# A change to a kernel

A Trainium2 kernel in raw Bass. Each change is traced through the code before it is run; then its result is given, and at the end why.

## The inputs

From the reference program:

~~~python
kernel_name = 'mk_conv_preact_d2_conv_nchw384_r4_29048f'
_drawn_inputs = setup_inputs
def setup_inputs(seed: int=0):
    np.random.seed(seed)
    _w = jnp.asarray
    def _rec_inputs():
        import jax
        import jax.numpy as jnp
        _gk = jax.random.key(seed)
        x = -0.0002221 + 1 * jax.random.normal(jax.random.fold_in(_gk, 1), (4, 96, 32, 32), jnp.float32)
        return x
    x = _rec_inputs()
    def _L0_conv_setup():
        import jax, jax.numpy as jnp
        import numpy as np
        NUM_HEADS = 8
        EPS = 1e-12
        def _l2norm(t):
            n = jnp.sqrt(jnp.sum(t * t, axis=-1, keepdims=True))
            return t / jnp.maximum(n, EPS)
        key = jax.random.key(seed)
        ks = jax.random.split(key, 4)
        c = 96
        x = jax.random.normal(ks[0], (4, c, 32, 32), dtype=jnp.float32)
        qkv_w = jax.random.normal(ks[1], (3 * c, c), dtype=jnp.float32) * (1.0 / np.sqrt(c))
        proj_w = jax.random.normal(ks[2], (c, c), dtype=jnp.float32) * (1.0 / np.sqrt(c))
        proj_b = jax.random.normal(ks[3], (c,), dtype=jnp.float32) * 0.01
        temperature = jnp.ones((NUM_HEADS, 1, 1), dtype=jnp.float32)
        return {'x': x, 'qkv_w': qkv_w, 'proj_w': proj_w, 'proj_b': proj_b, 'temperature': temperature}
    _L0_conv_all = _L0_conv_setup()
    _L0_conv_in = {k: v for k, v in _L0_conv_all.items() if k in ('qkv_w', 'proj_w', 'proj_b', 'temperature')}
    del _L0_conv_all
    def _L1_conv_setup():
        import jax, jax.numpy as jnp
        import numpy as np
        B, DIM, H, W = (2, 96, 64, 64)
        HID = DIM * 1
        P = 8
        key = jax.random.key(seed)
        k0, k1, k2, k3, k4 = jax.random.split(key, 5)
        x = jax.random.normal(k0, (B, DIM, H, W), jnp.float32)
        fft_filter = jax.random.normal(k1, (HID, P, P // 2 + 1), jnp.float32)
        w_in = jax.random.normal(k2, (HID, DIM), jnp.float32) * (1.0 / np.sqrt(DIM))
        w_dw = jax.random.normal(k3, (HID, 1, 3, 3), jnp.float32) * (1.0 / 3.0)
        w_out = jax.random.normal(k4, (DIM, HID // 2), jnp.float32) * (1.0 / np.sqrt(HID // 2))
        return {'x': x, 'fft_filter': fft_filter, 'w_in': w_in, 'w_dw': w_dw, 'w_out': w_out}
    _L1_conv_all = _L1_conv_setup()
    _L1_conv_in = {k: v for k, v in _L1_conv_all.items() if k in ('fft_filter', 'w_in', 'w_dw', 'w_out')}
    del _L1_conv_all
    return {'x': x, 'L0_conv_qkv_w': _L0_conv_in['qkv_w'], 'L0_conv_proj_w': _L0_conv_in['proj_w'], 'L0_conv_proj_b': _L0_conv_in['proj_b'], 'L0_conv_temperature': _L0_conv_in['temperature'], 'L1_conv_fft_filter': _L1_conv_in['fft_filter'], 'L1_conv_w_in': _L1_conv_in['w_in'], 'L1_conv_w_dw': _L1_conv_in['w_dw'], 'L1_conv_w_out': _L1_conv_in['w_out']}
def setup_inputs(seed=0):
    import zlib
    import numpy as np
    out = dict(_drawn_inputs(seed))
    spreads = {'L0_conv_temperature': (1.0, 0.6)}
    factors = {'L0_conv_proj_b': 6.22}
    for name, (base, spread) in spreads.items():
        noise = np.random.default_rng([zlib.crc32(name.encode()), seed]).standard_normal(out[name].shape)
        drawn = base * np.exp(spread * noise) if base else spread * noise
        out[name] = jnp.asarray(drawn.astype(out[name].dtype))
    for name, factor in factors.items():
        out[name] = (out[name] * factor).astype(out[name].dtype)
    return out
~~~

## The kernel

This version passes the check below. Parts that the changes do not touch are left out, as marked.

~~~python
import math
from contextlib import ExitStack
import numpy as np
import concourse.bass as bass
from concourse import mybir
ALU = mybir.AluOpType
ACT = mybir.ActivationFunctionType
AX = mybir.AxisListType
# ... lines 9 to 14 stand in the diff
EPS = 1e-5
L2_EPS = 1e-12
P = 8
FREQ = P * P
HALF = PIX // 2
STRIP = 128
STRIPS = HALF // STRIP
GATED = C // 2
# ... lines 23 to 29 stand in the diff
MASKED = -1e30
def frequencies():
    own = [(0, 0), (0, 4), (4, 0), (4, 4)]
    pairs = [(ky, kx) for kx in (1, 2, 3) for ky in range(P)] + [(ky, kx) for kx in (0, 4) for ky in (1, 2, 3)]
    return own, pairs
def basis():
    own, pairs = frequencies()
    y, x = np.meshgrid(np.arange(P), np.arange(P), indexing="ij")
    waves, back = [], []
# ... lines 39 to 45 left out
    return np.stack([w.ravel() for w in waves], 1), np.array(back)
def both_patches(block):
    out = np.zeros((2 * FREQ, 2 * FREQ), np.float32)
    out[:FREQ, :FREQ] = block
    out[FREQ:, FREQ:] = block
    return out
def filter_selection():
    own, pairs = frequencies()
    keys = own + [k for k in pairs for _ in range(2)]
    out = np.zeros((P * (P // 2 + 1), 2 * FREQ), np.float32)
    for f, (ky, kx) in enumerate(keys):
        for row in {ky, (-ky) % P} if kx in (0, 4) else {ky}:
# ... lines 58 to 114 stand in the diff
GELU_STEPS = [s for s in ACT_ORDER if s[0] == "gelu"]
GATE_STEPS = [s for s in DVE_ORDER if s[0] == "gate"]
def last_tap(b, h, t=TAPS - 1):
# ... lines 118 to 163 stand in the diff
        LM = sb("LM", [C, B, C])
# ... lines 165 to 199 stand in the diff
        bt_sum, bt_set = sem("bt_sum"), sem("bt_set")
        a_full, a_free = sem("a_full"), sem("a_free")
        v_full, v_free = sem("v_full"), sem("v_free")
        conv_sum, tap_set = sem("conv_sum"), sem("tap_set")
        gelu_set, gate_set = sem("gelu_set"), sem("gate_set")
        stored = sem("stored")
# ... lines 206 to 214 stand in the diff
                    _, b, h = step
                    sp.wait_ge(a_free, through(A_STEPS, step))
                    sp.dma_start(out[b][:, HALF * h:HALF * (h + 1)],
                                 X[:, b, HALF * h:HALF * (h + 1)]).then_inc(stored, 16)
            sp.wait_ge(stored, 16 * 2 * B)
        @block.gpsimd
# ... lines 221 to 227 stand in the diff
            nc.gpsimd.memset(PAD[:, :, 1:H + 1, 0::PW - 1], 0.0).then_inc(pool_set, 1)
            pool.wait_ge(pool_set, 2)
            nc.gpsimd.tensor_tensor(WARM[:, 1:2], ONES[0:1, 0:1], POWER[0:1, 0:1], ALU.pow)
            for step in DVE_ORDER:
                b = step[1]
                if step[0] == "var":
                    pool.wait_ge(var_set, b + 1)
                    nc.gpsimd.tensor_tensor(col(b, RSTD), col(b, VAR), POWER[:, 0:1], ALU.pow).then_inc(rstd_set, 1)
                elif step[0] == "logits":
                    pool.wait_ge(norm_set, b + 1)
                    nc.gpsimd.tensor_tensor(RN[:, b, :], NRM[:, b, :], POWER[:], ALU.pow).then_inc(rnorm_set, 1)
                elif step[0] == "group":
                    pool.wait_ge(var2_set, b + 1)
# ... lines 241 to 286 stand in the diff
                                         accum_out=col(b, SUM)).then_inc(exp_set, 1)
                elif step[0] == "gelu":
                    h = step[2]
                    act.wait_ge(tap_set, through(TAP_STEPS, last_tap(b, h)))
                    part = slice(HALF * h, HALF * (h + 1))
                    nc.scalar.activation(GE[:, b, part], ACC[GELU_AT:LANES, b, part], ACT.Gelu).then_inc(gelu_set, 1)
        @block.vector
        def _(dve):
            done = [0]
            def then(ins):
                done[0] += 1
                ins.then_inc(v_done, 1)
                dve.wait_ge(v_done, done[0])
            v = nc.vector
# ... lines 301 to 348 stand in the diff
                                    ALU.max).then_inc(norm_set, 1)
                elif name == "scale":
# ... lines 351 to 399 stand in the diff
                    if b == 0 and h == 0:
                        dve.wait_ge(filter_set, 1)
                    zs = Z[:, b, STRIPS * h:STRIPS * (h + 1), :]
                    for first, at in ((0, 0), (GATED, GELU_AT)):
                        ins = v.tensor_tensor(
                            zs[:, :, at:at + GATED],
                            VB[(n - 1) % 2][:, 0:STRIPS * C].rearrange("p (s c) -> p s c", c=C)[
                                :, :, first:first + GATED],
                            FREAL[:, first:first + GATED].unsqueeze(1).broadcast_to([2 * FREQ, STRIPS, GATED]),
                            ALU.mult)
                    ins.then_inc(v_free, 1)
                elif name == "tap":
                    t, part = step[2:]
                    rows = H // PARTS[b]
                    y = rows * part
                    acc = ACC[:, b, W * y:W * (y + rows)].rearrange("c (y x) -> c y x", x=W)
                    if t == PE_TAPS[b]:
                        dve.wait_ge(conv_sum, through(CONV_STEPS, ("conv", b, part if PARTS[b] == 2 else 1)))
                        before = (CV[0:LANES, part, :] if PARTS[b] == 2 else
                                  CV[0:LANES, :, :].rearrange("c h n -> c (h n)")).rearrange(
                                      "c (y x) -> c y x", x=W)
                    else:
# ... lines 422 to 428 stand in the diff
                    dve.wait_ge(gelu_set, through(GELU_STEPS, ("gelu", b, h)))
                    part = slice(HALF * h, HALF * (h + 1))
                    v.tensor_tensor(GT[:, b, part], GE[:, b, part], ACC[0:GATED, b, part],
                                    ALU.mult).then_inc(gate_set, 1)
        @block.tensor
        def _(pe):
            def mm(o, lhsT, rhs, start=True, stop=True):
                return nc.tensor.matmul(o, lhsT, rhs, start=start, stop=stop)
            ident = CST[0:C, K_IDENT:K_IDENT + C]
            group = CST[0:C, K_GROUP:K_GROUP + C]
# ... lines 439 to 506 stand in the diff
                elif name == "attend":
                    pe.wait_ge(attn_set, b + 1)
# ... lines 509 to 531 stand in the diff
                    pe.wait_ge(a_free, through(A_STEPS, ("spec", b, h)))
                    pe.wait_ge(filter_set, 1)
                    if n > 2:
                        pe.wait_ge(v_free, n - 2)
                    for s in range(STRIPS):
                        at = HALF * h + STRIP * s
                        ins = mm(VB[(n - 1) % 2][:, C * s:C * (s + 1)], XF[:, b, at:at + STRIP], BT[:, b, :])
                    ins.then_inc(v_full, 1)
                elif name == "conv":
                    h = step[2]
# ... lines 542 to 548 stand in the diff
                    for t in range(PE_TAPS[b]):
                        dy, dx = divmod(t, 3)
                        ins = mm(CV[0:LANES, h, :], DIAG[:, t, :],
                                 PAD[:, b, ROWS * h + dy:ROWS * (h + 1) + dy, dx:dx + W],
                                 start=(t == 0), stop=(t == PE_TAPS[b] - 1))
                    ins.then_inc(conv_sum, 1)
def kernel(**inputs):
    import concourse.bacc as bacc
# ... lines 557 to 581 stand in the diff
    args = [nc.dram_tensor(k, v.shape, mybir.dt.from_np(v.dtype), kind="ExternalInput").ap()
            for k, v in arrays.items()]
    out = nc.dram_tensor("out", [B, C, PIX], F32, kind="ExternalOutput").ap()
    build(nc, *args, out)
    r = run_bass_kernel_spmd(nc, [arrays], core_ids=[0])
    got = np.asarray(r.results[0]["out"])
    return got.reshape(B, C, 2, STRIPS, ROWS, P).transpose(0, 1, 2, 4, 3, 5).reshape(B, C, H, W)
~~~

## The check

Each version is built for the chip and then run in the instruction-level simulator with its race detector on. The run must end, and the outputs must be finite and agree with the reference within bounds. A version can fail by a data race, a semaphore race, a deadlock, NaN or inf, wrong values, a read of memory that it has not written, or a refusal by the build. The simulator fills memory that was never written with NaN and refuses most reads of bytes that still belong to an earlier tile.

## Change 1, to the kernel above

~~~diff
--- before.py
+++ after.py
@@ -9,6 +9,7 @@
 F32 = mybir.dt.float32
 B, C, H, W = 4, 96, 32, 32
 PIX = H * W
+C1 = C + 1
 HEADS = 8
 HD = C // HEADS
 GROUP = C // 32
@@ -23,7 +24,7 @@
 GELU_AT = 64
 LANES = GELU_AT + GATED
 TAPS = 9
-PE_TAPS = (2, 2, 3, 3)
+PE_TAPS = (2, 2, 2, 3)
 PARTS = (1, 1, 1, 2)
 PW = W + 2
 ROWS = H // 2
@@ -58,57 +59,57 @@
             share = 0.5 if kx in (0, 4) and ky not in (0, 4) else 1.0
             out[row * (P // 2 + 1) + kx, f] = out[row * (P // 2 + 1) + kx, FREQ + f] = share
     return out
-K_IDENT, K_GROUP, K_MASK, K_DFT, K_BACK, K_SEL = 0, 112, 208, 304, 432, 560
-K_EARLY = 208
+K_GROUP, K_DFT, K_IDENT = 0, 96, 224
+K_EARLY = 336
+K_MASK, K_BACK, K_SEL = 336, 432, 560
 K_ALL = 688
+W_QK, W_V, W_VT, W_PROJ, W_IN, W_IDENT, W_BIAS, W_TEMP = 0, 192, 288, 384, 480, 576, 672, 673
+W_ALL = 674
+L_FILTER, L_OUT, L_DW = 0, 96, 192
+L_ALL = 192 + TAPS
 def constants():
     waves, back = basis()
     out = np.zeros((128, K_ALL), np.float32)
     out[:LANES, K_IDENT:K_IDENT + LANES] = np.eye(LANES)
-    out[:C, K_GROUP:K_GROUP + C] = np.kron(np.eye(C // GROUP), np.full((GROUP, GROUP), 1 / GROUP))
+    out[:C, K_GROUP:K_GROUP + C] = np.kron(np.eye(C // GROUP), np.full((GROUP, GROUP), 1 / (GROUP * PIX)))
     out[:C, K_MASK:K_MASK + C] = MASKED * (1 - np.kron(np.eye(HEADS), np.ones((HD, HD))))
     out[:, K_DFT:K_DFT + 128] = both_patches(waves)
     out[:, K_BACK:K_BACK + 128] = both_patches((waves * back).T)
     out[:P * (P // 2 + 1), K_SEL:K_SEL + 128] = filter_selection()
     return out
-def unit_spectrum():
-    out = np.zeros((1, B * PIX), np.float32)
-    out[0, ::FREQ] = FREQ
-    return out
 def steps(text):
     return [(w.split(".")[0], *map(int, w.split(".")[1:])) for w in text.split()]
 PE_ORDER = steps("""
-    stats.0 stats.1 turn.0.0 turn.0.1 setup.0 stats.2 turn.1.0 turn.1.1 gram.0 gram.1 project.0 turn.2.0
-    project.1 logits.0 turn.2.1 logits.1 stats.3 spec.0.0 softmax.0 gram.2 softmax.1 spec.0.1 attend.0
-    turn.3.0 mix.0 attend.1 turn.3.1 second.0 mix.1 spec.1.0 square.0 second.1 spec.1.1 group.0 square.1
-    gram.3 group.1 fold.0 spec.2.0 project.2 filter.0.0 logits.2 fold.1 filter.0.1 project.3 back.0.0
-    back.0.1 logits.3 softmax.2 filter.1.0 filter.1.1 softmax.3 conv.0.0 attend.2 conv.0.1 mix.2
-    spec.2.1 back.1.0 second.2 attend.3 back.1.1 square.2 spec.3.0 conv.1.0 group.2 spec.3.1 mix.3
-    conv.1.1 fold.2 second.3 filter.2.0 filter.2.1 square.3 back.2.0 group.3 back.2.1 conv.2.0 conv.2.1
-    fold.3 final.0.0 filter.3.0 filter.3.1 back.3.0 back.3.1 conv.3.0 conv.3.1 final.0.1 final.1.0
-    final.1.1 final.2.0 final.2.1 final.3.0 final.3.1
+    gram.0 spec.0.0 stats.0 gram.1 shift.0 spec.0.1 project.0 stats.1 spec.1.0 logits.0 gram.2 shift.1
+    softmax.0 setup.0 stats.2 gram.3 attend.0 project.1 spec.1.1 logits.1 mix.0 stats.3 spec.2.0
+    second.0 softmax.1 spec.2.1 square.0 spec.3.0 group.0 attend.1 spec.3.1 mix.1 fold.0 second.1
+    shift.2 square.1 filter.0.0 project.2 group.1 filter.0.1 logits.2 back.0.0 back.0.1 fold.1 softmax.2
+    shift.3 filter.1.0 project.3 attend.2 filter.1.1 logits.3 mix.2 conv.0.0 second.2 softmax.3 conv.0.1
+    square.2 attend.3 back.1.0 back.1.1 mix.3 group.2 conv.1.0 conv.1.1 second.3 fold.2 filter.2.0
+    filter.2.1 square.3 back.2.0 group.3 back.2.1 conv.2.0 conv.2.1 fold.3 filter.3.0 filter.3.1
+    back.3.0 back.3.1 conv.3.0 conv.3.1 final.0.0 final.0.1 final.1.0 final.1.1 final.2.0 final.2.1
+    final.3.0 final.3.1
 """)
 ACT_ORDER = steps("""
-    norm.0 norm.1 turn.0.0 turn.0.1 turn.1.0 turn.1.1 norm.2 turn.2.0 turn.2.1 spec.0.0 softmax.0 norm.3
-    softmax.1 spec.0.1 turn.3.0 turn.3.1 spec.1.0 spec.1.1 spec.2.0 back.0.0 back.0.1 softmax.2
-    softmax.3 spec.2.1 back.1.0 back.1.1 spec.3.0 spec.3.1 gelu.0.0 gelu.0.1 back.2.0 back.2.1 gelu.1.0
-    gelu.1.1 final.0.0 back.3.0 back.3.1 gelu.2.0 gelu.2.1 final.0.1 final.1.0 gelu.3.0 final.1.1
-    final.2.0 final.2.1 gelu.3.1 final.3.0 final.3.1
+    spec.0.0 spec.0.1 spec.1.0 softmax.0 spec.1.1 spec.2.0 softmax.1 spec.2.1 spec.3.0 spec.3.1 back.0.0
+    back.0.1 softmax.2 softmax.3 back.1.0 back.1.1 back.2.0 gelu.0.0 back.2.1 gelu.0.1 back.3.0 back.3.1
+    gelu.1.0 gelu.1.1 final.0.0 final.0.1 gelu.2.0 gelu.2.1 final.1.0 final.1.1 final.2.0 gelu.3.0
+    final.2.1 final.3.0 gelu.3.1 final.3.1
 """)
 DVE_ORDER = steps("""
-    half.0 stats.0 half.1 var.0 stats.1 norm.0 var.1 half.2 norm.1 half.3 stats.2 stats.3 var.2 setup.0
-    norm.2 gram.0 gram.1 project.0 project.1 logits.0 logits.1 scale.0 var.3 scale.1 softmax.0 norm.3
-    attend.0 softmax.1 gram.2 q1.0 attend.1 mix.0 q1.1 second.0 mix.1 square.0 second.1 group.0 square.1
-    weigh.0 gram.3 group.1 fold.0 weigh.1 project.2 filter.0.0 fold.1 logits.2 filter.0.1 scale.2
-    project.3 logits.3 softmax.2 scale.3 filter.1.0 attend.2 filter.1.1 softmax.3 q1.2 attend.3
-    tap.0.2.0 mix.2 tap.0.3.0 second.2 tap.0.4.0 square.2 q1.3 tap.0.5.0 group.2 tap.0.6.0 mix.3 weigh.2
-    tap.0.7.0 fold.2 second.3 tap.0.8.0 filter.2.0 tap.1.2.0 square.3 filter.2.1 tap.1.3.0 tap.1.4.0
-    group.3 tap.1.5.0 weigh.3 tap.1.6.0 gate.0.0 tap.1.7.0 fold.3 tap.1.8.0 tap.2.3.0 filter.3.0
-    tap.2.4.0 filter.3.1 tap.2.5.0 gate.0.1 tap.2.6.0 gate.1.0 tap.2.7.0 gate.1.1 tap.2.8.0 tap.3.3.0
-    tap.3.4.0 gate.2.0 tap.3.5.0 gate.2.1 tap.3.6.0 tap.3.7.0 tap.3.8.0 tap.3.3.1 tap.3.4.1 gate.3.0
-    tap.3.5.1 tap.3.6.1 tap.3.7.1 tap.3.8.1 gate.3.1
+    gram.0 var.0 norm.0 gram.1 shift.0 project.0 var.1 logits.0 norm.1 scale.0 gram.2 softmax.0 var.2
+    shift.1 attend.0 norm.2 setup.0 project.1 q1.0 gram.3 logits.1 mix.0 scale.1 var.3 second.0
+    softmax.1 norm.3 square.0 attend.1 group.0 q1.1 weigh.0 mix.1 fold.0 second.1 shift.2 square.1
+    filter.0.0 project.2 group.1 filter.0.1 logits.2 weigh.1 scale.2 fold.1 softmax.2 shift.3 attend.2
+    project.3 q1.2 filter.1.0 logits.3 filter.1.1 mix.2 scale.3 second.2 softmax.3 attend.3 tap.0.2.0
+    q1.3 square.2 tap.0.3.0 group.2 tap.0.4.0 mix.3 tap.0.5.0 weigh.2 tap.0.6.0 fold.2 second.3
+    tap.0.7.0 filter.2.0 filter.2.1 square.3 tap.0.8.0 tap.1.2.0 group.3 tap.1.3.0 weigh.3 tap.1.4.0
+    tap.1.5.0 fold.3 tap.1.6.0 filter.3.0 tap.1.7.0 filter.3.1 tap.1.8.0 tap.2.2.0 tap.2.3.0 tap.2.4.0
+    tap.2.5.0 gate.0.0 tap.2.6.0 gate.0.1 tap.2.7.0 gate.1.0 tap.2.8.0 tap.3.3.0 gate.1.1 tap.3.4.0
+    tap.3.5.0 gate.2.0 tap.3.6.0 gate.2.1 tap.3.7.0 tap.3.8.0 tap.3.3.1 tap.3.4.1 gate.3.0 tap.3.5.1
+    tap.3.6.1 tap.3.7.1 tap.3.8.1 gate.3.1
 """)
-A_STEPS = [s for s in PE_ORDER if s[0] in ("turn", "spec", "back", "final")]
+A_STEPS = [s for s in PE_ORDER if s[0] in ("spec", "back", "final")]
 V_STEPS = [s for s in PE_ORDER if s[0] == "filter"]
 TAP_STEPS = [s for s in DVE_ORDER if s[0] == "tap"]
 CONV_STEPS = [s for s in PE_ORDER if s[0] == "conv"]
@@ -118,46 +119,36 @@
     return ("tap", b, t, h if PARTS[b] == 2 else 0)
 def through(steps, step):
     return steps.index(step) + 1
-def build(nc, x, wqkT, wv, projT, proj_b, temp, filt, w_inT, w_outT, w_dw, consts, unit, out):
+def build(nc, x, xT, consts, weights, late, out):
     with ExitStack() as ctx:
         def sb(name, shape):
             return ctx.enter_context(nc.sbuf_tensor(name, shape, F32))
         def sem(name):
             return ctx.enter_context(nc.semaphore(name))
         X = sb("X", [C, B, PIX])
-        XN = sb("XN", [C, B, PIX])
-        XNT = sb("XNT", [STRIP, B, 2 * STRIPS, C])
-        XF = sb("XF", [C + 1, B, PIX])
+        XT = sb("XT", [STRIP, B, 2 * STRIPS, C1])
+        XF = sb("XF", [C1, B, PIX])
         Z = sb("Z", [STRIP, B, 2 * STRIPS, LANES])
         PAD = sb("PAD", [LANES, B, H + 2, PW])
         ACC = sb("ACC", [LANES, B, PIX])
         GE = sb("GE", [GATED, B, PIX])
         GT = sb("GT", [GATED, B, PIX])
         CST = sb("CST", [128, K_ALL])
-        WQK = sb("WQK", [C, 2 * C])
-        WV = sb("WV", [C, C])
-        PRJ = sb("PRJ", [C, C])
-        WIN = sb("WIN", [C, C])
-        WOUT = sb("WOUT", [GATED, C])
-        FLT = sb("FLT", [P * (P // 2 + 1), C])
+        WTS = sb("WTS", [C1, W_ALL])
+        LATE = sb("LATE", [128, L_ALL])
         FREAL = sb("FREAL", [2 * FREQ, C])
-        DW = sb("DW", [LANES, TAPS])
         DIAG = sb("DIAG", [LANES, max(PE_TAPS), LANES])
-        PB = sb("PB", [C, 1])
-        TEMP = sb("TEMP", [C, 1])
-        ONES = sb("ONES", [C, 1])
-        MEANW = sb("MEANW", [C, 1])
+        ONES = sb("ONES", [C1, 1])
         POWER = sb("POWER", [C, 2])
         WARM = sb("WARM", [1, 2])
-        BN = sb("BN", [C, B, 2, 6])
-        MV = sb("MV", [C, B, 2])
-        SG = sb("SG", [C, B, 1])
-        ST = sb("ST", [C, B, 16])
-        NEGVAR, VAR, RSTD, STD, SHIFT, MEANXN, BIAS, RQ, NMAX, SUM, RSUM, TT, NV2, V2E, R2 = (
-            range(15))
-        G = sb("G", [C, B, C])
-        TK = sb("TK", [C, B, C])
-        QQ = sb("QQ", [C, B, 2 * C])
+        ST = sb("ST", [C1, B, 12])
+        NEGMEAN, NEGVAR, VAR, RSTD, SHIFT, BIAS, RQ, NMAX, SUM, RSUM, V2E, R2 = range(12)
+        G = sb("G", [C1, B, C1 + 1])
+        DUMP = sb("DUMP", [C, C])
+        WA = sb("WA", [C1, B, 2 * C])
+        U = sb("U", [C, B, 1])
+        TK = sb("TK", [C1, B, C])
+        QQ = sb("QQ", [C1, B, 2 * C])
         NRM = sb("NRM", [C, B, 2])
         RN = sb("RN", [C, B, 2])
         KL = sb("KL", [C, B, C])
@@ -165,35 +156,36 @@
         PR = sb("PR", [C, B, C])
         PJ = sb("PJ", [C, B, C])
         Q1 = sb("Q1", [C, B, C])
-        A = sb("A", [C, B, C + 1])
-        AT = sb("AT", [C, B, C])
-        AGA = sb("AGA", [C, B, C])
+        M = sb("M", [C, B, C1])
+        AT = sb("AT", [C1, B, C])
+        AGA = sb("AGA", [C1, B, C])
         S2 = sb("S2", [C, B, 2])
-        WI = sb("WI", [C, B, C])
-        BT = sb("BT", [C + 1, B, C])
+        V2 = sb("V2", [C, B, 1])
+        WI = sb("WI", [C1, B, C])
+        BT = sb("BT", [C1, B, C])
         def col(b, which):
-            return ST[:, b, which:which + 1]
+            return ST[0:C, b, which:which + 1]
         CH = [ctx.enter_context(nc.psum_tensor(f"CH{i}", [128, 512], F32)) for i in range(2)]
         AB = [ctx.enter_context(nc.psum_tensor(f"AB{i}", [128, 512], F32)) for i in range(2)]
         VB = [ctx.enter_context(nc.psum_tensor(f"VB{i}", [128, 512], F32)) for i in range(2)]
         CV = ctx.enter_context(nc.psum_tensor("CV", [128, 2, 512], F32))
         x_in = [sem(f"x_in{b}") for b in range(B)]
+        xt_in = [sem(f"xt_in{b}") for b in range(B)]
         early_in, weights_in, late_in = sem("early_in"), sem("weights_in"), sem("late_in")
         pool_set = sem("pool_set")
         diag_set, filter_sum, filter_set = sem("diag_set"), sem("filter_sum"), sem("filter_set")
         v_done = sem("v_done")
-        half_set, other_half_set = sem("half_set"), sem("other_half_set")
-        stats_set, group_mean = sem("stats_set"), sem("group_mean")
-        sg_set = sem("sg_set")
-        shift_set, std_set, bias_set = sem("shift_set"), sem("std_set"), sem("bias_set")
-        var_set, rstd_set, xn_set, mean_set = sem("var_set"), sem("rstd_set"), sem("xn_set"), sem("mean_set")
-        gram_sum, gram_set = sem("gram_sum"), sem("gram_set")
+        gram_sum, gram_set, diagonal_set = sem("gram_sum"), sem("gram_set"), sem("diagonal_set")
+        group_mean, negmean_set = sem("group_mean"), sem("negmean_set")
+        var_set, rstd_set, shift_set = sem("var_set"), sem("rstd_set"), sem("shift_set")
+        scaled_set, shift_sum, wa_set, u_set = sem("scaled_set"), sem("shift_sum"), sem("wa_set"), sem("u_set")
         qk_sum, qk_set, logit_sum = sem("qk_sum"), sem("qk_set"), sem("logit_sum")
         norm_set, rnorm_set, logit_set = sem("norm_set"), sem("rnorm_set"), sem("logit_set")
         kl_set, turned_sum = sem("kl_set"), sem("turned_sum")
         rq_set = sem("rq_set")
         exp_set, attn_set = sem("exp_set"), sem("attn_set")
-        q1_sum, q1_set, m_sum, a_set = sem("q1_sum"), sem("q1_set"), sem("m_sum"), sem("a_set")
+        q1_sum, q1_set, m_sum = sem("q1_sum"), sem("q1_set"), sem("m_sum")
+        at_set, m_set, bias_set = sem("at_set"), sem("m_set"), sem("bias_set")
         ag_sum, aga_set, square_sum, s2_set = sem("ag_sum"), sem("aga_set"), sem("square_sum"), sem("s2_set")
         group2_sum, var2_set, rstd2_set, wi_set = sem("group2_sum"), sem("var2_set"), sem("rstd2_set"), sem("wi_set")
         column_set = sem("column_set")
@@ -206,9 +198,10 @@
         block = ctx.enter_context(nc.Block())
         @block.sync
         def _(sp):
-            sp.dma_start(X[:, 0, :], x[0]).then_inc(x_in[0], 16)
-            sp.dma_start(CST[:, 0:K_EARLY], consts[:, 0:K_EARLY]).then_inc(early_in, 16)
+            sp.dma_start(XT[:, 0], xT[0]).then_inc(xt_in[0], 16)
             for b in range(1, B):
+                sp.dma_start(XT[:, b], xT[b]).then_inc(xt_in[b], 16)
+            for b in range(B):
                 sp.dma_start(X[:, b, :], x[b]).then_inc(x_in[b], 16)
             for step in ACT_ORDER:
                 if step[0] == "final":
@@ -221,7 +214,11 @@
         def _(pool):
             nc.gpsimd.memset(POWER[:], -0.5).then_inc(pool_set, 1)
             nc.gpsimd.memset(ONES[:], 1.0).then_inc(pool_set, 1)
-            nc.gpsimd.memset(MEANW[:], 1.0 / PIX).then_inc(pool_set, 1)
+            pool.wait_ge(pool_set, 2)
+            nc.gpsimd.memset(ST[C:C1, :, RSTD:RSTD + 1], 1.0).then_inc(pool_set, 1)
+            pool.wait_ge(pool_set, 3)
+            nc.gpsimd.memset(WI[C:C1, :, :], 0.0).then_inc(pool_set, 1)
+            pool.wait_ge(pool_set, 4)
             nc.gpsimd.memset(Z[:, :, :, GATED:GELU_AT].rearrange("p b s z -> p (b s) z"),
                              0.0).then_inc(pool_set, 1)
             nc.gpsimd.memset(PAD[:, :, 0::H + 1, :], 0.0).then_inc(pool_set, 1)
@@ -241,46 +238,33 @@
                     nc.gpsimd.tensor_tensor(col(b, R2), col(b, V2E), POWER[:, 0:1], ALU.pow).then_inc(rstd2_set, 1)
         @block.scalar
         def _(act):
-            act.dma_start(WQK[:], wqkT).then_inc(weights_in, 16)
-            act.dma_start(WV[:], wv).then_inc(weights_in, 16)
-            act.dma_start(PRJ[:], projT).then_inc(weights_in, 16)
-            act.dma_start(PB[:], proj_b).then_inc(weights_in, 16)
-            act.dma_start(TEMP[:], temp).then_inc(weights_in, 16)
-            act.dma_start(WIN[:], w_inT).then_inc(weights_in, 16)
+            act.dma_start(CST[:, 0:K_EARLY], consts[:, 0:K_EARLY]).then_inc(early_in, 16)
+            act.dma_start(WTS[:], weights).then_inc(weights_in, 16)
             act.dma_start(CST[:, K_EARLY:K_ALL], consts[:, K_EARLY:K_ALL]).then_inc(late_in, 16)
-            act.dma_start(FLT[:], filt).then_inc(late_in, 16)
-            act.dma_start(DW[:], w_dw).then_inc(late_in, 16)
-            act.dma_start(WOUT[:], w_outT).then_inc(late_in, 16)
-            act.dma_start(XF[C:C + 1, :, :].rearrange("p b n -> p (b n)"), unit).then_inc(late_in, 16)
+            act.dma_start(LATE[:], late).then_inc(late_in, 16)
             act.wait_ge(pool_set, 1)
             nc.scalar.activation(WARM[:, 0:1], POWER[0:1, 0:1], ACT.Exp)
             n = 0
             for step in ACT_ORDER:
                 b = step[1]
-                if step[0] in ("turn", "spec", "back", "final"):
+                if step[0] in ("spec", "back", "final"):
                     h = step[2]
                     bank = AB[n % 2]
                     n += 1
                     act.wait_ge(a_full, n)
                     bias, func = 0.0, ACT.Copy
-                    if step[0] == "turn":
-                        dst = XNT[:, b, STRIPS * h:STRIPS * (h + 1), :]
-                        src = bank[:, 0:STRIPS * C].rearrange("p (s c) -> p s c", c=C)
-                    elif step[0] == "spec":
-                        dst, src = XF[0:C, b, HALF * h:HALF * (h + 1)], bank[0:C, :]
+                    if step[0] == "spec":
+                        dst, src = XF[:, b, HALF * h:HALF * (h + 1)], bank[0:C1, :]
                     elif step[0] == "back":
                         if b == 0 and h == 0:
-                            act.wait_ge(pool_set, 6)
+                            act.wait_ge(pool_set, 7)
                         dst = PAD[:, b, 1 + ROWS * h:1 + ROWS * (h + 1), 1:1 + W]
                         src = bank[0:LANES, :].rearrange("c (y x) -> c y x", x=W)
                     else:
+                        act.wait_ge(bias_set, b + 1)
                         dst, src = X[:, b, HALF * h:HALF * (h + 1)], bank[0:C, :]
                         bias, func = col(b, BIAS), ACT.Identity
                     nc.scalar.activation(dst, src, func, bias=bias).then_inc(a_free, 1)
-                elif step[0] == "norm":
-                    act.wait_ge(shift_set, b + 1)
-                    nc.scalar.activation(XN[:, b, :], X[:, b, :], ACT.Identity, bias=col(b, SHIFT),
-                                         scale=col(b, RSTD)).then_inc(xn_set, 1)
                 elif step[0] == "softmax":
                     act.wait_ge(logit_set, b + 1)
                     nc.scalar.activation(PR[:, b, :], LM[:, b, :], ACT.Exp, bias=col(b, NMAX),
@@ -301,48 +285,48 @@
             for step in DVE_ORDER:
                 name, b = step[0], step[1]
                 ps = CH[b % 2]
-                if name == "half":
-                    dve.wait_ge(x_in[b], 16)
-                    v.bn_stats(BN[:, b, 0, :], X[:, b, 0:HALF]).then_inc(half_set, 1)
-                elif name == "stats":
-                    v.bn_stats(BN[:, b, 1, :], X[:, b, HALF:PIX]).then_inc(other_half_set, 1)
-                    dve.wait_ge(half_set, b + 1)
-                    dve.wait_ge(other_half_set, b + 1)
-                    then(v.bn_aggr(MV[:, b, :], BN[:, b, :, :].rearrange("p h s -> p (h s)")))
-                    v.scalar_tensor_tensor(MV[:, b, 1:2], MV[:, b, 0:1], MV[:, b, 0:1], MV[:, b, 1:2],
-                                           ALU.mult, ALU.add).then_inc(stats_set, 1)
+                if name == "gram":
+                    dve.wait_ge(gram_sum, b + 1)
+                    v.tensor_copy(G[:, b, 0:C1], CV[0:C1, 0, 0:C1]).then_inc(gram_set, 1)
+                    dve.wait_ge(gram_set, b + 1)
+                    if b == 0:
+                        dve.wait_ge(early_in, 16)
+                    else:
+                        dve.wait_ge(diagonal_set, b)
+                    v.scalar_tensor_tensor(DUMP[:], G[0:C, b, 0:C], 1.0, CST[0:C, K_IDENT:K_IDENT + C],
+                                           ALU.mult, ALU.mult,
+                                           accum_out=G[0:C, b, C1:C1 + 1]).then_inc(diagonal_set, 1)
                 elif name == "var":
                     dve.wait_ge(group_mean, b + 1)
                     mean, square = CV[0:C, 1, 2 * b:2 * b + 1], CV[0:C, 1, 2 * b + 1:2 * b + 2]
                     then(v.tensor_scalar(col(b, NEGVAR), mean, mean, square, ALU.mult, ALU.subtract))
                     v.tensor_scalar(col(b, VAR), col(b, NEGVAR), -1.0, EPS, ALU.mult, ALU.add).then_inc(var_set, 1)
-                    v.tensor_copy(SG[:, b, 0:1], mean).then_inc(sg_set, 1)
+                    v.tensor_scalar(col(b, NEGMEAN), mean, -1.0, None, ALU.mult).then_inc(negmean_set, 1)
                 elif name == "norm":
-                    dve.wait_ge(sg_set, b + 1)
+                    dve.wait_ge(negmean_set, b + 1)
                     dve.wait_ge(rstd_set, b + 1)
-                    v.scalar_tensor_tensor(col(b, SHIFT), SG[:, b, 0:1], -1.0, col(b, RSTD),
-                                           ALU.mult, ALU.mult).then_inc(shift_set, 1)
-                    dve.wait_ge(shift_set, b + 1)
-                    v.tensor_scalar(col(b, MEANXN), MV[:, b, 0:1], col(b, RSTD), col(b, SHIFT),
-                                    ALU.mult, ALU.add).then_inc(mean_set, 1)
-                    v.tensor_tensor(col(b, STD), col(b, VAR), col(b, RSTD), ALU.mult).then_inc(std_set, 1)
+                    v.tensor_tensor(col(b, SHIFT), col(b, NEGMEAN), col(b, RSTD), ALU.mult).then_inc(shift_set, 1)
+                    if b == 0:
+                        dve.wait_ge(weights_in, 16)
+                    v.tensor_scalar(WA[0:C, b, :], WTS[0:C, W_QK:W_QK + 2 * C], col(b, RSTD), None,
+                                    ALU.mult).then_inc(scaled_set, 1)
+                elif name == "shift":
+                    dve.wait_ge(shift_sum, b + 1)
+                    v.tensor_copy(WA[C:C1, b, :], ps[C:C1, 192:192 + 2 * C]).then_inc(wa_set, 1)
+                    v.tensor_copy(U[:, b, :], ps[0:C, 400:401]).then_inc(u_set, 1)
                 elif name == "setup":
                     dve.wait_ge(filter_sum, 1)
                     v.tensor_copy(FREAL[:], VB[0][:, 0:C]).then_inc(filter_set, 1)
-                    dve.wait_ge(late_in, 16 * 5)
+                    dve.wait_ge(late_in, 16 * 2)
                     for t in range(max(PE_TAPS)):
-                        v.tensor_scalar(DIAG[:, t, :], CST[0:LANES, K_IDENT:K_IDENT + LANES], DW[:, t:t + 1],
+                        v.tensor_scalar(DIAG[:, t, :], CST[0:LANES, K_IDENT:K_IDENT + LANES], LATE[0:LANES, L_DW + t:L_DW + t + 1],
                                         None, ALU.mult).then_inc(diag_set, 1)
-                elif name == "gram":
-                    dve.wait_ge(gram_sum, b + 1)
-                    v.tensor_copy(G[:, b, :], CV[0:C, 0, 0:C]).then_inc(gram_set, 1)
-                    if b == 0:
-                        dve.wait_ge(weights_in, 16 * 6)
-                    v.tensor_tensor(col(b, BIAS), SG[:, b, 0:1], PB[:], ALU.add).then_inc(bias_set, 1)
                 elif name == "project":
                     dve.wait_ge(qk_sum, b + 1)
-                    v.tensor_copy(TK[:, b, :], ps[0:C, C:2 * C]).then_inc(qk_set, 1)
-                    v.tensor_tensor(QQ[:, b, :], WQK[:], ps[0:C, 0:2 * C], ALU.mult).then_inc(qk_set, 1)
+                    dve.wait_ge(scaled_set, b + 1)
+                    dve.wait_ge(wa_set, b + 1)
+                    v.tensor_copy(TK[:, b, :], ps[0:C1, C:2 * C]).then_inc(qk_set, 1)
+                    v.tensor_tensor(QQ[:, b, :], WA[:, b, :], ps[0:C1, 0:2 * C], ALU.mult).then_inc(qk_set, 1)
                 elif name == "logits":
                     dve.wait_ge(logit_sum, b + 1)
                     v.tensor_scalar(NRM[:, b, :], ps[0:C, 384:386], L2_EPS * L2_EPS, None,
@@ -351,49 +335,56 @@
                     dve.wait_ge(rnorm_set, b + 1)
                     v.tensor_scalar(KL[:, b, :], ps[0:C, 192:192 + C], RN[:, b, 1:2], None,
                                     ALU.mult).then_inc(kl_set, 1)
-                    v.tensor_tensor(col(b, RQ), RN[:, b, 0:1], TEMP[:], ALU.mult).then_inc(rq_set, 1)
+                    v.tensor_tensor(col(b, RQ), RN[:, b, 0:1], WTS[0:C, W_TEMP:W_TEMP + 1], ALU.mult).then_inc(rq_set, 1)
                 elif name == "softmax":
                     dve.wait_ge(turned_sum, b + 1)
                     dve.wait_ge(rq_set, b + 1)
+                    if b == 0:
+                        dve.wait_ge(late_in, 16 * 2)
                     then(v.scalar_tensor_tensor(LM[:, b, :], ps[0:C, 288:288 + C], col(b, RQ),
                                                 CST[0:C, K_MASK:K_MASK + C], ALU.mult, ALU.add))
                     v.tensor_reduce(col(b, NMAX), LM[:, b, :], AX.X, ALU.max, negate=True).then_inc(logit_set, 1)
                 elif name == "attend":
                     dve.wait_ge(exp_set, b + 1)
                     then(v.reciprocal(col(b, RSUM), col(b, SUM)))
-                    v.tensor_scalar(PJ[:, b, :], PRJ[:], col(b, RSUM), None, ALU.mult).then_inc(attn_set, 1)
+                    v.tensor_scalar(PJ[:, b, :], WTS[0:C, W_PROJ:W_PROJ + C], col(b, RSUM), None, ALU.mult).then_inc(attn_set, 1)
                 elif name == "q1":
                     dve.wait_ge(q1_sum, b + 1)
                     v.tensor_copy(Q1[:, b, :], ps[0:C, 0:C]).then_inc(q1_set, 1)
                 elif name == "mix":
                     dve.wait_ge(m_sum, b + 1)
-                    dve.wait_ge(std_set, b + 1)
-                    v.scalar_tensor_tensor(AT[:, b, :], CST[0:C, K_IDENT:K_IDENT + C], col(b, STD),
-                                           ps[0:C, 192:192 + C], ALU.mult, ALU.add).then_inc(a_set, 1)
-                    v.scalar_tensor_tensor(A[:, b, 0:C], CST[0:C, K_IDENT:K_IDENT + C], col(b, STD),
-                                           ps[0:C, 96:96 + C], ALU.mult, ALU.add).then_inc(a_set, 1)
+                    if b == 0:
+                        dve.wait_ge(pool_set, 3)
+                    v.scalar_tensor_tensor(AT[:, b, :], ps[0:C1, 192:192 + C], ST[:, b, RSTD:RSTD + 1],
+                                           WTS[:, W_IDENT:W_IDENT + C], ALU.mult, ALU.add).then_inc(at_set, 1)
+                    v.tensor_copy(M[:, b, 0:C], ps[0:C, 288:288 + C]).then_inc(m_set, 1)
+                    v.tensor_tensor(col(b, BIAS), ps[0:C, 384:385], WTS[0:C, W_BIAS:W_BIAS + 1],
+                                    ALU.add).then_inc(bias_set, 1)
                 elif name == "second":
                     dve.wait_ge(ag_sum, b + 1)
-                    v.tensor_tensor(AGA[:, b, :], AT[:, b, :], ps[0:C, 288:288 + C], ALU.mult).then_inc(aga_set, 1)
+                    dve.wait_ge(at_set, b + 1)
+                    v.tensor_tensor(AGA[:, b, :], AT[:, b, :], ps[0:C1, 0:C], ALU.mult).then_inc(aga_set, 1)
                 elif name == "square":
                     dve.wait_ge(square_sum, b + 1)
-                    then(v.tensor_scalar(S2[:, b, 0:1], ps[0:C, 384:385], PB[:, 0:1], None, ALU.add))
-                    then(v.tensor_tensor(col(b, TT), S2[:, b, 0:1], ps[0:C, 384:385], ALU.add))
-                    v.scalar_tensor_tensor(S2[:, b, 1:2], col(b, TT), PB[:, 0:1], ps[0:C, 385:386],
-                                           ALU.mult, ALU.add).then_inc(s2_set, 1)
+                    v.tensor_copy(S2[:, b, :], ps[0:C, 386:388]).then_inc(s2_set, 1)
                 elif name == "group":
                     dve.wait_ge(group2_sum, b + 1)
                     mean, square = ps[0:C, 480:481], ps[0:C, 481:482]
-                    then(v.tensor_scalar(col(b, NV2), mean, mean, square, ALU.mult, ALU.subtract))
-                    v.tensor_scalar(col(b, V2E), col(b, NV2), -1.0, EPS, ALU.mult, ALU.add).then_inc(var2_set, 1)
-                    v.tensor_scalar(A[:, b, C:C + 1], mean, -1.0, PB[:, 0:1],
-                                    ALU.mult, ALU.add).then_inc(column_set, 1)
+                    then(v.tensor_scalar(V2[:, b, :], mean, mean, square, ALU.mult, ALU.subtract))
+                    v.tensor_scalar(col(b, V2E), V2[:, b, :], -1.0, EPS, ALU.mult, ALU.add).then_inc(var2_set, 1)
+                    dve.wait_ge(bias_set, b + 1)
+                    v.tensor_scalar(M[:, b, C:C1], mean, -1.0, col(b, BIAS), ALU.mult, ALU.add).then_inc(column_set, 1)
                 elif name == "weigh":
                     dve.wait_ge(rstd2_set, b + 1)
-                    v.tensor_scalar(WI[:, b, :], WIN[:], col(b, R2), None, ALU.mult).then_inc(wi_set, 1)
+                    v.tensor_scalar(WI[0:C, b, :], WTS[0:C, W_IN:W_IN + C], col(b, R2), None,
+                                    ALU.mult).then_inc(wi_set, 1)
                 elif name == "fold":
                     dve.wait_ge(bt_sum, b + 1)
-                    v.tensor_copy(BT[:, b, :], ps[0:C + 1, 0:C]).then_inc(bt_set, 1)
+                    dve.wait_ge(wi_set, b + 1)
+                    if b == 0:
+                        dve.wait_ge(pool_set, 4)
+                    v.scalar_tensor_tensor(BT[:, b, :], ps[0:C1, 96:96 + C], ST[:, b, RSTD:RSTD + 1],
+                                           WI[:, b, :], ALU.mult, ALU.add).then_inc(bt_set, 1)
                 elif name == "filter":
                     h, n = step[2], through(V_STEPS, step)
                     dve.wait_ge(v_full, n)
@@ -422,7 +413,7 @@
                         dve.wait_ge(tap_set, through(TAP_STEPS, ("tap", b, t - 1, part)))
                         before = acc
                     dy, dx = divmod(t, 3)
-                    v.scalar_tensor_tensor(acc, PAD[:, b, y + dy:y + dy + rows, dx:dx + W], DW[:, t:t + 1],
+                    v.scalar_tensor_tensor(acc, PAD[:, b, y + dy:y + dy + rows, dx:dx + W], LATE[0:LANES, L_DW + t:L_DW + t + 1],
                                            before, ALU.mult, ALU.add).then_inc(tap_set, 1)
                 elif name == "gate":
                     h = step[2]
@@ -439,68 +430,73 @@
             for step in PE_ORDER:
                 name, b = step[0], step[1]
                 ps = CH[b % 2]
-                if name in ("turn", "spec", "back", "final"):
+                if name in ("spec", "back", "final"):
                     h, n = step[2], through(A_STEPS, step)
                     bank = AB[(n - 1) % 2]
                     if n > 2:
                         pe.wait_ge(a_free, n - 2)
-                    if name == "turn":
-                        pe.wait_ge(xn_set, b + 1)
+                    if name == "spec":
+                        pe.wait_ge(xt_in[b], 16)
+                        if b == 0 and h == 0:
+                            pe.wait_ge(early_in, 16)
                         for s in range(STRIPS):
-                            at = HALF * h + STRIP * s
-                            ins = nc.tensor.transpose(bank[:, C * s:C * (s + 1)], XN[:, b, at:at + STRIP], ident)
-                    elif name == "spec":
-                        pe.wait_ge(a_free, through(A_STEPS, ("turn", b, h)))
-                        if b == 0 and h == 0:
-                            pe.wait_ge(late_in, 16 * 5)
-                        for s in range(STRIPS):
-                            ins = mm(bank[0:C, STRIP * s:STRIP * (s + 1)], XNT[:, b, STRIPS * h + s, :],
+                            ins = mm(bank[0:C1, STRIP * s:STRIP * (s + 1)], XT[:, b, STRIPS * h + s, :],
                                      CST[:, K_DFT:K_DFT + 128])
                     elif name == "back":
                         pe.wait_ge(v_free, through(V_STEPS, ("filter", b, h)))
                         if b == 0 and h == 0:
-                            pe.wait_ge(pool_set, 4)
+                            pe.wait_ge(pool_set, 5)
                         rows = bank[0:LANES, :].rearrange("c (y s x) -> c s y x", s=STRIPS, x=P)
                         for s in range(STRIPS):
                             ins = mm(rows[:, s], Z[:, b, STRIPS * h + s, :], CST[:, K_BACK:K_BACK + 128])
                     else:
-                        if b == 0 and h == 0:
-                            pe.wait_ge(bias_set, B)
-                        mm(bank[0:C, :], AT[:, b, :], XN[:, b, HALF * h:HALF * (h + 1)], stop=False)
+                        pe.wait_ge(x_in[b], 16)
+                        pe.wait_ge(at_set, b + 1)
+                        mm(bank[0:C, :], AT[0:C, b, :], X[:, b, HALF * h:HALF * (h + 1)], stop=False)
                         pe.wait_ge(gate_set, through(GATE_STEPS, ("gate", b, h)))
-                        ins = mm(bank[0:C, :], WOUT[:],
+                        ins = mm(bank[0:C, :], LATE[0:GATED, L_OUT:L_OUT + C],
                                  GT[:, b, :].rearrange("p (h y s x) -> p h s y x", h=2, y=ROWS, x=P)[:, h],
                                  start=False)
                     ins.then_inc(a_full, 1)
-                elif name == "stats":
-                    pe.wait_ge(stats_set, b + 1)
-                    if b == 0:
-                        pe.wait_ge(early_in, 16)
-                    mm(CV[0:C, 1, 2 * b:2 * b + 2], group, MV[:, b, :]).then_inc(group_mean, 1)
                 elif name == "gram":
-                    pe.wait_ge(a_free, through(A_STEPS, ("turn", b, 1)))
+                    pe.wait_ge(xt_in[b], 16)
                     if b:
                         pe.wait_ge(gram_set, b)
                     for s in range(2 * STRIPS):
-                        ins = mm(CV[0:C, 0, 0:C], XNT[:, b, s, :], XNT[:, b, s, :], start=(s == 0),
+                        ins = mm(CV[0:C1, 0, 0:C1], XT[:, b, s, :], XT[:, b, s, :], start=(s == 0),
                                  stop=(s == 2 * STRIPS - 1))
                     ins.then_inc(gram_sum, 1)
-                elif name == "setup":
-                    pe.wait_ge(late_in, 16 * 5)
-                    mm(VB[0][:, 0:C], CST[0:P * (P // 2 + 1), K_SEL:K_SEL + 128], FLT[:]).then_inc(filter_sum, 1)
-                elif name == "project":
+                elif name == "stats":
                     pe.wait_ge(gram_set, b + 1)
-                    if b == 0:
-                        pe.wait_ge(weights_in, 16 * 6)
-                        pe.wait_ge(pool_set, 3)
+                    pe.wait_ge(diagonal_set, b + 1)
+                    if b == 0:
+                        pe.wait_ge(early_in, 16)
+                    else:
+                        pe.wait_ge(negmean_set, b)
+                    mm(CV[0:C, 1, 2 * b:2 * b + 2], group, G[0:C, b, C:C1 + 1]).then_inc(group_mean, 1)
+                elif name == "shift":
+                    pe.wait_ge(shift_set, b + 1)
+                    if b == 0:
+                        pe.wait_ge(weights_in, 16)
                     if b >= 2:
                         pe.wait_ge(bt_set, b - 1)
-                    mm(ps[0:C, 0:2 * C], G[:, b, :], WQK[:]).then_inc(qk_sum, 1)
+                    mm(ps[C:C1, 192:192 + 2 * C], col(b, SHIFT), WTS[0:C, W_QK:W_QK + 2 * C])
+                    mm(ps[0:C, 400:401], WTS[0:C, W_VT:W_VT + C], col(b, SHIFT)).then_inc(shift_sum, 1)
+                elif name == "setup":
+                    pe.wait_ge(late_in, 16 * 2)
+                    mm(VB[0][:, 0:C], CST[0:P * (P // 2 + 1), K_SEL:K_SEL + 128], LATE[0:P * (P // 2 + 1), L_FILTER:L_FILTER + C]).then_inc(filter_sum, 1)
+                elif name == "project":
+                    pe.wait_ge(scaled_set, b + 1)
+                    pe.wait_ge(wa_set, b + 1)
+                    pe.wait_ge(u_set, b + 1)
+                    mm(ps[0:C1, 0:2 * C], G[:, b, 0:C1], WA[:, b, :]).then_inc(qk_sum, 1)
                 elif name == "logits":
                     pe.wait_ge(qk_set, 2 * (b + 1))
+                    if b == 0:
+                        pe.wait_ge(pool_set, 2)
                     mm(ps[0:C, 384:385], QQ[:, b, 0:C], ONES[:])
                     mm(ps[0:C, 385:386], QQ[:, b, C:2 * C], ONES[:])
-                    mm(ps[0:C, 192:192 + C], TK[:, b, :], WQK[:, 0:C]).then_inc(logit_sum, 1)
+                    mm(ps[0:C, 192:192 + C], TK[:, b, :], WA[:, b, 0:C]).then_inc(logit_sum, 1)
                 elif name == "softmax":
                     pe.wait_ge(kl_set, b + 1)
                     mm(ps[0:C, 288:288 + C], KL[:, b, :], ident).then_inc(turned_sum, 1)
@@ -509,23 +505,26 @@
                     mm(ps[0:C, 0:C], PR[:, b, :], PJ[:, b, :]).then_inc(q1_sum, 1)
                 elif name == "mix":
                     pe.wait_ge(q1_set, b + 1)
-                    mm(ps[0:C, 192:192 + C], WV[:], Q1[:, b, :])
-                    mm(ps[0:C, 96:96 + C], Q1[:, b, :], WV[:]).then_inc(m_sum, 1)
+                    mm(ps[0:C, 192:192 + C], WTS[0:C, W_V:W_V + C], Q1[:, b, :])
+                    mm(ps[C:C1, 192:192 + C], U[:, b, :], Q1[:, b, :])
+                    mm(ps[0:C, 288:288 + C], Q1[:, b, :], WTS[0:C, W_V:W_V + C])
+                    mm(ps[0:C, 384:385], Q1[:, b, :], U[:, b, :]).then_inc(m_sum, 1)
                 elif name == "second":
-                    pe.wait_ge(a_set, 2 * (b + 1))
-                    pe.wait_ge(mean_set, b + 1)
-                    mm(ps[0:C, 384:385], AT[:, b, :], col(b, MEANXN))
-                    mm(ps[0:C, 288:288 + C], G[:, b, :], AT[:, b, :]).then_inc(ag_sum, 1)
+                    pe.wait_ge(at_set, b + 1)
+                    pe.wait_ge(bias_set, b + 1)
+                    mm(ps[0:C, 386:387], AT[:, b, :], G[:, b, C:C1])
+                    mm(ps[0:C1, 0:C], G[:, b, 0:C1], AT[:, b, :]).then_inc(ag_sum, 1)
                 elif name == "square":
                     pe.wait_ge(aga_set, b + 1)
-                    mm(ps[0:C, 385:386], AGA[:, b, :], MEANW[:]).then_inc(square_sum, 1)
+                    mm(ps[0:C, 387:388], AGA[:, b, :], ONES[:]).then_inc(square_sum, 1)
                 elif name == "group":
                     pe.wait_ge(s2_set, b + 1)
                     mm(ps[0:C, 480:482], group, S2[:, b, :]).then_inc(group2_sum, 1)
                 elif name == "fold":
+                    pe.wait_ge(m_set, b + 1)
                     pe.wait_ge(column_set, b + 1)
                     pe.wait_ge(wi_set, b + 1)
-                    mm(ps[0:C + 1, 0:C], A[:, b, :], WI[:, b, :]).then_inc(bt_sum, 1)
+                    mm(ps[0:C1, 96:96 + C], M[:, b, :], WI[0:C, b, :]).then_inc(bt_sum, 1)
                 elif name == "filter":
                     h, n = step[2], through(V_STEPS, step)
                     pe.wait_ge(bt_set, b + 1)
@@ -542,7 +541,7 @@
                     pe.wait_ge(a_free, through(A_STEPS, ("back", b, 1)))
                     if b == 0:
                         pe.wait_ge(gram_set, B)
-                        pe.wait_ge(sg_set, B)
+                        pe.wait_ge(negmean_set, B)
                         pe.wait_ge(diag_set, max(PE_TAPS))
                     else:
                         pe.wait_ge(tap_set, through(TAP_STEPS, last_tap(b - 1, h, PE_TAPS[b - 1])))
@@ -557,25 +556,33 @@
     from concourse.bass_utils import run_bass_kernel_spmd
     f32 = np.float32
     qkv = np.asarray(inputs["L0_conv_qkv_w"])
-    w_out = np.asarray(inputs["L1_conv_w_out"])
     gates_first = np.r_[GATED:C, 0:GATED]
-    dw = np.zeros((LANES, TAPS), f32)
-    dw[:GATED] = np.asarray(inputs["L1_conv_w_dw"]).reshape(C, TAPS)[GATED:]
-    dw[GELU_AT:] = np.asarray(inputs["L1_conv_w_dw"]).reshape(C, TAPS)[:GATED]
     x = np.asarray(inputs["x"]).reshape(B, C, 2, ROWS, STRIPS, P).transpose(0, 1, 2, 4, 3, 5)
+    weights = np.zeros((C1, W_ALL), f32)
+    weights[:C, W_QK:W_QK + 2 * C] = qkv[:2 * C].T
+    weights[:C, W_V:W_V + C] = qkv[2 * C:]
+    weights[:C, W_VT:W_VT + C] = qkv[2 * C:].T
+    weights[:C, W_PROJ:W_PROJ + C] = np.asarray(inputs["L0_conv_proj_w"]).T
+    weights[:C, W_IN:W_IN + C] = np.asarray(inputs["L1_conv_w_in"]).T[:, gates_first]
+    weights[:C, W_IDENT:W_IDENT + C] = np.eye(C)
+    weights[C, W_IDENT:W_IDENT + C] = np.asarray(inputs["L0_conv_proj_b"])
+    weights[:C, W_BIAS] = np.asarray(inputs["L0_conv_proj_b"])
+    weights[:C, W_TEMP] = np.repeat(np.asarray(inputs["L0_conv_temperature"]).reshape(HEADS), HD)
+    late = np.zeros((128, L_ALL), f32)
+    late[:P * (P // 2 + 1), L_FILTER:L_FILTER + C] = (
+        np.asarray(inputs["L1_conv_fft_filter"]).reshape(C, P * (P // 2 + 1)).T[:, gates_first])
+    late[:GATED, L_OUT:L_OUT + C] = np.asarray(inputs["L1_conv_w_out"]).T
+    taps = np.asarray(inputs["L1_conv_w_dw"]).reshape(C, TAPS)
+    late[:GATED, L_DW:L_DW + TAPS] = taps[GATED:]
+    late[GELU_AT:LANES, L_DW:L_DW + TAPS] = taps[:GATED]
+    xT = np.ones((B, STRIP, 2 * STRIPS, C1), f32)
+    xT[..., :C] = x.reshape(B, C, 2 * STRIPS, STRIP).transpose(0, 3, 2, 1)
     arrays = {
         "x": x.reshape(B, C, PIX),
-        "wqkT": qkv[:2 * C].T,
-        "wv": qkv[2 * C:],
-        "projT": np.asarray(inputs["L0_conv_proj_w"]).T,
-        "proj_b": np.asarray(inputs["L0_conv_proj_b"]).reshape(C, 1),
-        "temp": np.repeat(np.asarray(inputs["L0_conv_temperature"]).reshape(HEADS), HD).reshape(C, 1),
-        "filt": np.asarray(inputs["L1_conv_fft_filter"]).reshape(C, P * (P // 2 + 1)).T[:, gates_first],
-        "w_inT": np.asarray(inputs["L1_conv_w_in"]).T[:, gates_first],
-        "w_outT": w_out.T,
-        "w_dw": dw,
+        "xT": xT,
         "consts": constants(),
-        "unit": unit_spectrum(),
+        "weights": weights,
+        "late": late,
     }
     arrays = {f"in_{k}": np.ascontiguousarray(v) for k, v in arrays.items()}
     nc = bacc.Bacc("TRN2", target_bir_lowering=False, num_devices=1)
~~~

### Trace

1. Hunks in order.
   - Constants: `C1 = 97`; `PE_TAPS` for batch 2 falls from 3 to 2.
   - `constants()`: relaid out, `K_EARLY = 336`, group matrix now divided by `GROUP * PIX`. `unit_spectrum` is gone.
   - Three step orders are rewritten; `turn`, `half` and ACT's `norm` vanish, PE/DVE `shift` appears.
   - Buffers: `XN`, `XNT` and separate weights go; `XT`, `WTS`, `LATE`, `WA`, `U`, `DUMP`, `M`, `V2` come. `G`, `TK`, `QQ`, `AT`, `AGA`, `WI`, `ST` gain partition 96.
   - Semaphores: new `xt_in`, `diagonal_set`, `negmean_set`, `scaled_set`, `shift_sum`, `wa_set`, `u_set`, `at_set`, `m_set`.
   - DMAs: SP loads `XT`, `X`; ACT loads `CST` in two parts, `WTS`, `LATE`.
   - Pool: memsets of `ST[C:C1,...]` and `WI[C:C1]`.
   - ACT, DVE, PE bodies and host arrays follow.

2. Load counts. `early_in` and `weights_in` have one DMA each, waited at 16. `late_in` has two, waited at `16 * 2`, the full total. The Trainium skill says only the full count means all data landed; every wait is full. Each `xt_in[b]` and `x_in[b]` has one DMA.

3. Is each constant covered by a wait before use? `K_GROUP` 0–96, `K_DFT` 96–224 and `K_IDENT` 224–336 all lie in the early part. PE waits `early_in` at spec.0.0, DVE at gram.0. `K_MASK` is late: DVE softmax.0 waits `late_in, 16 * 2`. `K_BACK`, `K_SEL`, `LATE` on PE: setup.0 waits late and precedes back and final. DVE setup.0 waits late before `DIAG` and taps. `WTS`: DVE norm.0 and PE shift.0 wait `weights_in`. Covered.

4. `pool_set` by hand: POWER 1, ONES 2, ST row 3, WI row 4, Z 5, two PADs 6 and 7. PE logits.0 waits 2 for ONES; DVE mix.0 waits 3 for the ST row; fold.0 waits 4 for WI; PE back waits 5 for Z; ACT back waits 7 for PAD. All increments come from one queue, which the skill calls strict FIFO. POWER and ONES are followed by explicit waits of 2, then 3, then 4. Across Q7 cores the skill warns only about one Pool instruction reading another's output; these memsets do not.

5. Statistics. gram.0 accumulates eight `XT^T XT` products in `CV[0:97, 0, 0:97]`; the host's last column is ones, so column 96 is the pixel sum and G[96][96] is 1024. The DVE copies 97 columns, waits `gram_set`, then writes the diagonal into column 97 of `G`, which has 98. The stats operand is `G[0:C, b, C:C1 + 1]`, the sum and the sum of squares; the group matrix divides by 3·1024. Does the accumulator output sum with add? Only a builder detail would settle that; the Trainium skill does not give that instruction's reduction operator. With add it gives the diagonal. With multiply the off-diagonal zeros would give 0. A residual doubt stays.
   `DUMP` is reused: batch b waits `diagonal_set, b`, so the write is ordered.

6. CV bank 0: gram.b waits `gram_set, b`, so the copy of b−1 is finished; the diagonal reads SBUF. Bank 1: stats.b waits `negmean_set, b`, the increment on the last of var's PSUM readers. conv.0 waits `gram_set, B` and `negmean_set, B`. No collision.

7. Bank CH0 for batch 0. shift writes row 96, columns 192–383, and column 400. DVE copies both; project waits `wa_set` and `u_set`. project writes 0–191; logits waits `qk_set` of 2(b+1), both reads done. softmax waits `kl_set`, after NRM and KL reads. attend waits `attn_set`, after the LM read through exp. mix waits `q1_set`. second waits `bias_set`, on the last of three DVE reads. square waits `aga_set`, group `s2_set`, fold `column_set`, again on the last reader. Batch 2's shift waits `bt_set, 1`, batch 3's waits 2. The bank is handed over each time.

8. The one-row matmul `ps[C:C1, 192:384]`: output starts at partition 96 with one output column, K = 96. Is that legal? The skill lists 0/32/64/96 as column tile starts, and M = 1 fits quadrant 3. `start=True` clears only quadrant 3 bits of that bank, and no accumulation is open there. The same holds for mix's `U` product. Legal by those rules. DVE's copy `WA[C:C1]` reads PSUM partition 96 and writes partition 96.

9. Values. `WA` is Wqk·rstd with row 96 = Wqk·shift, so WA^T G WA is the Gram of projected normalised pixels. TK and QQ use 97 rows, and ONES has 97. mix: `AT` rows 0–95 are M^T·rstd + I; row 96 is U^T Q1·1 + proj_b, matching the bias row the host puts at `weights[C, W_IDENT...]`. `BIAS` = Q1^T U + proj_b agrees. second's sum is AT^T·G[:,96]; square is ones^T(AT∘G AT); both are pixel sums, divided by the new group matrix. fold: `M` [o,c] against WI gives [c,h], times rstd plus WI; column 96 holds BIAS − mean, and row 96 adds zero. final uses raw `X`, `AT[0:C]`, plus BIAS. Consistent.

10. `XF` row 96 used to come from `unit`. Now spec writes 97 rows: ones through the DFT. The old row held FREQ at each 64th position, which a constant patch gives under this basis; the waves' body is partly left out, but the first own frequency is (0, 0). Row 96 is written before the filter, which waits `a_free` through its spec.

11. Order cycles. Early: PE shift.1 needs norm.1; DVE has logits.0, norm.1 first, whose PE partners precede shift.1. DVE var.2 needs stats.2, which follows PE softmax.0 and setup.0, both fed by scale.0 and DMA. DVE project.1 follows setup.0; PE reaches project.1 after attend.0, already fed. Pool follows DVE order: var.1 before logits.0, agreeing with the waits.
    Middle: fold.0 needs weigh.0, before DVE mix.1. shift.3 needs fold.1 (`bt_set` 2), earlier on DVE; PE fold.1 precedes it. softmax.2 on ACT follows back.0.1, fed by filter.0.1. conv.1.0 needs back.1.1, `a_free` 12, and tap.0.2.0.
    Late: conv.3 waits tap.2.2.0 (the new `PE_TAPS` of 2), which DVE reaches after conv.2.1. final.2.0 needs gate.2.0, hence gelu.2.0, which needs tap.2.8.0; ACT has only final.0.x before it. gelu.3.0 sits after final.2.0, needs tap.3.8.0, placed after gate.2.1. gelu.3.1 follows final.3.0, which needs gate.3.0 and gelu.3.0. No cycle.

12. ACT's order of spec, back, final equals PE's, so AB parity agrees. VB0: setup fills it, filter.0.0 waits `filter_set`. X halves: final waits `x_in`; ACT overwrites after `a_full`, SP stores after `a_free`.

13. Same-engine DVE reads: NEGMEAN waits `negmean_set`, V2 uses `then`, M's column waits `bias_set`, AGA waits `at_set`, fold waits `wi_set`. WA rows wait `scaled_set` and `wa_set`. RSTD rows come after `rstd_set` at norm. Two-input SBUF operands all start in quadrant 0.

14. Forecast: no fault was found. The riskiest new access is the PSUM row at partition 96, closed by `pe.wait_ge(u_set, b + 1)` for order and by the 0/32/64/96 rule for placement; the accumulator output remains the main doubt. A pass is forecast.

Verdict before the run: it passes the check (chance of passing: 85 in 100).

### Result

The version passed the check.

## Why change 1 passed

A near version failed with a data race:

~~~text
RaceCondition: Serialization hazard (Pool instruction with Q7 core 6 writing SBUF partitions 96-111 then Pool instruction with Q7 core 0 writing SBUF partitions 96-111): the earlier instruction is Pool instruction #6 and engine Pool is only synchronized with Pool instructions through #4 when the current instruction issues; two Q7 cores both reading, or both writing, the same 16 SBUF partitions at the same time can corrupt data and hang the Pool engine (seen on trn2 hardware). Make the Pool engine wait for the earlier instruction's completion before it issues the current one.
Earlier instruction:
[cut]
~~~

From that version to this one:

~~~diff
--- before.py
+++ after.py
@@ -215,6 +215,9 @@
             nc.gpsimd.memset(POWER[:], -0.5).then_inc(pool_set, 1)
             nc.gpsimd.memset(ONES[:], 1.0).then_inc(pool_set, 1)
+            pool.wait_ge(pool_set, 2)
             nc.gpsimd.memset(ST[C:C1, :, RSTD:RSTD + 1], 1.0).then_inc(pool_set, 1)
+            pool.wait_ge(pool_set, 3)
             nc.gpsimd.memset(WI[C:C1, :, :], 0.0).then_inc(pool_set, 1)
+            pool.wait_ge(pool_set, 4)
             nc.gpsimd.memset(Z[:, :, :, GATED:GELU_AT].rearrange("p b s z -> p (b s) z"),
                              0.0).then_inc(pool_set, 1)
~~~

The easiest place to break was the run of Pool memsets that the change extends. `ST[C:C1, :, RSTD:RSTD + 1]` and `WI[C:C1, :, :]` start at partition 96 and cover one partition. In a Pool compute instruction the cores are counted from the operand's start partition, so core 0 serves partition 96 there. The later memset of `Z`, which has 128 partitions from 0, uses core 6 for partitions 96-111.

Without waits, two different cores can write those 16 partitions at once. The rule comes from the message: "two Q7 cores both reading, or both writing, the same 16 SBUF partitions at the same time can corrupt data". Its pair is core 6 in the earlier instruction and core 0 in the later one. The message does not give the lines, but of the printed Pool instructions only `ONES`, with 97 partitions from 0, writes partition 96 through core 6 ahead of a one-row memset (`POWER` ends at partition 95). The pair is therefore `ONES` followed by one of the one-row memsets.

The printed version separates every such pair. `pool.wait_ge(pool_set, 2)` completes `POWER` and `ONES` before the `ST` row, `pool.wait_ge(pool_set, 3)` completes that row before the `WI` row (both on core 0, so not such a pair), and `pool.wait_ge(pool_set, 4)` completes the `WI` row before `Z` and `PAD`. The near version differs by just these three lines.

On a chip. No chip run of this version is shown, and a pass in the simulator leaves that open.

The trace in hindsight. The forecast was right, but the trace missed the riskiest place. The counts in step 4 are right, but its last sentence draws a false conclusion: "the skill warns only about one Pool instruction reading another's output; these memsets do not" treats the hazard as absent. Two memsets writing the same 16 partitions through different cores are a hazard, by the message; of the waits that the step lists, those of 2 and 4 are what remove it. Step 14 therefore names the wrong riskiest access, the PSUM row at partition 96. The pass settles step 5's doubt over `accum_out` for the simulator: with a multiplying accumulator the diagonal column would be 0 and the values wrong. Step 10 rested partly on left-out lines of the basis. The pass also agrees with the bank hand-over of step 7 and the order of step 11.

To carry over. When a change adds a Pool memset starting at a partition other than 0, map its Q7 cores from that start and check that a completion wait or an explicit drain separates it from each Pool instruction that writes the same 16 partitions through another core.
